# Sign-flipped layer norm with fused scale and bias, transpose-mode turns of the normed tiles, and a separate buffer in the softplus sum

A Trainium2 kernel in raw Bass, reviewed for correctness before it was run.

## The reference

~~~python
import numpy as np
import jax
import jax.numpy as jnp
def _softmax(x, axis=-1):
    return jax.nn.softmax(x, axis=axis)
def _gelu(x):
    return jax.nn.gelu(x, approximate=True)
def _silu(x):
    return jax.nn.silu(x)
def _sigmoid(x):
    return jax.nn.sigmoid(x)
def _layernorm(x, axis=-1, eps=1e-05):
    m = jnp.mean(x, axis=axis, keepdims=True)
    v = jnp.var(x, axis=axis, keepdims=True)
    return (x - m) / jnp.sqrt(v + eps)
def _scatter_add(tgt, idx, src, axis=0):
    return tgt.at[idx].add(src)
def _segment_sum(src, seg, n):
    return jax.ops.segment_sum(src, seg, n)
kernel_name = 'mk_macaron_d1_jaxref_r4_18c11b'
def setup_inputs(seed: int=0):
    np.random.seed(seed)
    _w = jnp.asarray
    def _L0_attn_setup():
        import jax, jax.numpy as jnp
        import numpy as np
        import math
        E, N, K, R = (256, 16, 4, 64)
        B, L = (2, 512)
        key = jax.random.key(seed)
        ks = jax.random.split(key, 8)
        gn = lambda k, sh, sc: jax.random.normal(k, sh, dtype=jnp.float32) * sc
        W_z = gn(ks[0], (E, E), E ** (-0.5))
        W_params = gn(ks[1], (R + 2 * N, E), E ** (-0.5))
        conv_w = gn(ks[2], (E, 1, K), 0.5)
        dt_std = R ** (-0.5) * 0.1
        W_dt = jax.random.uniform(ks[3], (E, R), jnp.float32, -dt_std, dt_std)
        b_dt = jnp.full((E,), math.log(math.expm1(0.001)), dtype=jnp.float32)
        A_log = jnp.tile(jnp.log(jnp.arange(1, N + 1, dtype=jnp.float32))[None, :], (E, 1))
        D = jnp.ones((E,), dtype=jnp.float32)
        W_out = gn(ks[4], (E, E), E ** (-0.5))
        x = jax.random.normal(ks[5], (B, L, E), dtype=jnp.float32)
        return dict(x=x, W_z=W_z, W_params=W_params, conv_w=conv_w, W_dt=W_dt, b_dt=b_dt, A_log=A_log, D=D, W_out=W_out)
    _L0_attn_in = _L0_attn_setup()
    def _L0_ffn_setup():
        import jax, jax.numpy as jnp
        import numpy as np
        DIM = 256
        HIDDEN = 768
        SCALE = 1.0 / 127.0
        def _dequant(w_int, dtype):
            return w_int.astype(dtype) * jnp.asarray(SCALE, dtype)
        key = jax.random.key(seed)
        k_x, k_g, k_u, k_d = jax.random.split(key, 4)
        x = jax.random.normal(k_x, (4, 512, DIM), dtype=jnp.float32)
        w_gate = jax.random.randint(k_g, (HIDDEN, DIM), -127, 128, dtype=jnp.int32)
        w_up = jax.random.randint(k_u, (HIDDEN, DIM), -127, 128, dtype=jnp.int32)
        w_down = jax.random.randint(k_d, (DIM, HIDDEN), -127, 128, dtype=jnp.int32)
        return {'x': x, 'w_gate': w_gate, 'w_up': w_up, 'w_down': w_down}
    _L0_ffn_in = _L0_ffn_setup()
    _d = {'L0_attn_x': _L0_attn_in['x'], 'L0_attn_W_z': _L0_attn_in['W_z'], 'L0_attn_W_params': _L0_attn_in['W_params'], 'L0_attn_conv_w': _L0_attn_in['conv_w'], 'L0_attn_W_dt': _L0_attn_in['W_dt'], 'L0_attn_b_dt': _L0_attn_in['b_dt'], 'L0_attn_A_log': _L0_attn_in['A_log'], 'L0_attn_D': _L0_attn_in['D'], 'L0_attn_W_out': _L0_attn_in['W_out'], 'L0_ffn_w_gate': _L0_ffn_in['w_gate'], 'L0_ffn_w_up': _L0_ffn_in['w_up'], 'L0_ffn_w_down': _L0_ffn_in['w_down']}
    _x0 = _d['L0_attn_x']
    _d['L0_attn_x'] = jax.random.normal(jax.random.fold_in(jax.random.key(seed), 1), (16, 1024, 256), dtype=_x0.dtype)
    del _x0
    return _d
def reference(L0_attn_x, L0_attn_W_z, L0_attn_W_params, L0_attn_conv_w, L0_attn_W_dt, L0_attn_b_dt, L0_attn_A_log, L0_attn_D, L0_attn_W_out, L0_ffn_w_gate, L0_ffn_w_up, L0_ffn_w_down):
    def _L0_attn_ref(x, W_z, W_params, conv_w, W_dt, b_dt, A_log, D, W_out):
        import jax, jax.numpy as jnp
        import numpy as np
        import math
        E, N, K, R = (256, 16, 4, 64)
        B, L = (2, 512)
        b, l, e = x.shape
        n = A_log.shape[1]
        r = W_dt.shape[1]
        k = conv_w.shape[-1]
        z = x @ W_z.T
        params = x @ W_params.T
        dt_unproj = params[..., :r]
        C_proj = params[..., r + n:]
        dt = jax.nn.softplus(dt_unproj @ W_dt.T + b_dt)
        xc = jax.lax.conv_general_dilated(x.transpose(0, 2, 1), conv_w, (1,), [(k - 1, 0)], dimension_numbers=('NCH', 'OIH', 'NCH'), feature_group_count=e)
        u = jax.nn.silu(xc.transpose(0, 2, 1))
        A = -jnp.exp(A_log)
        A_tilde = jnp.exp(dt[..., None] * A[None, None])
        B_tilde = jnp.where(jnp.abs(A)[None, None] < 1e-05, dt[..., None], (A_tilde - 1.0) / (A[None, None] + 1e-10))
        h0 = B_tilde[:, 0] * u[:, 0, :, None]
        def step(h, inp):
            a, bt, uu = inp
            h_new = a * h + bt * uu[..., None]
            return (h_new, h_new)
        xs = (A_tilde[:, :-1].transpose(1, 0, 2, 3), B_tilde[:, :-1].transpose(1, 0, 2, 3), u[:, :-1].transpose(1, 0, 2))
        _, hs = jax.lax.scan(step, h0, xs)
        h = jnp.concatenate([h0[None], hs], axis=0).transpose(1, 0, 2, 3)
        y = jnp.einsum('bln,blen->ble', C_proj, h)
        y_ssm = y + u * D
        y_gated = y_ssm * jax.nn.silu(z)
        return y_gated @ W_out.T
    def _L0_ffn_ref(x, w_gate, w_up, w_down):
        import jax, jax.numpy as jnp
        import numpy as np
        DIM = 256
        HIDDEN = 768
        SCALE = 1.0 / 127.0
        def _dequant(w_int, dtype):
            return w_int.astype(dtype) * jnp.asarray(SCALE, dtype)
        wg = _dequant(w_gate, x.dtype)
        wu = _dequant(w_up, x.dtype)
        wd = _dequant(w_down, x.dtype)
        gate = jnp.einsum('bsd,hd->bsh', x, wg)
        up = jnp.einsum('bsd,hd->bsh', x, wu)
        h = jax.nn.silu(gate) * up
        return jnp.einsum('bsh,dh->bsd', h, wd)
    x = L0_attn_x
    x = x + 0.5 * _L0_ffn_ref(_layernorm(x, axis=-1), L0_ffn_w_gate, L0_ffn_w_up, L0_ffn_w_down)
    x = x + _L0_attn_ref(_layernorm(x, axis=-1), L0_attn_W_z, L0_attn_W_params, L0_attn_conv_w, L0_attn_W_dt, L0_attn_b_dt, L0_attn_A_log, L0_attn_D, L0_attn_W_out)
    x = x + 0.5 * _L0_ffn_ref(_layernorm(x, axis=-1), L0_ffn_w_gate, L0_ffn_w_up, L0_ffn_w_down)
    return x
_drawn_inputs = setup_inputs
def setup_inputs(seed=0):
    import zlib
    import numpy as np
    out = dict(_drawn_inputs(seed))
    spreads = {'L0_attn_b_dt': (-6.907255172729492, 0.6), 'L0_attn_D': (1.0, 0.6)}
    factors = {'L0_attn_W_z': 8.0,
     'L0_attn_W_params': 8.0,
     'L0_attn_conv_w': 8.0,
     'L0_attn_W_dt': 8.0,
     'L0_attn_A_log': 8.0,
     'L0_attn_W_out': 8.0}
    for name, (base, spread) in spreads.items():
        noise = np.random.default_rng([zlib.crc32(name.encode()), seed]).standard_normal(out[name].shape)
        drawn = base * np.exp(spread * noise) if base else spread * noise
        out[name] = jnp.asarray(drawn.astype(out[name].dtype))
    for name, factor in factors.items():
        out[name] = (out[name] * factor).astype(out[name].dtype)
    return out
~~~

## The kernel before

This version passed the check below.

Parts that the change does not touch are left out, as marked.

~~~python
from contextlib import ExitStack
import numpy as np
import concourse.bass as bass
from concourse import mybir
ALU = mybir.AluOpType
ACT = mybir.ActivationFunctionType
AX_X = mybir.AxisListType.X
F32 = mybir.dt.float32
F32R = mybir.dt.float32r
F16 = mybir.dt.float16
I32 = mybir.dt.int32
P = 128
B, L, E = 16, 1024, 256
HID = 768
N, KW, R = 16, 4, 64
EH = E // P
CH = 512
NC = L // CH
TJ = CH // P
HM = HID // P
DECAYS = 5
TERMS = 2
SPREADS = 3
HIDS = 9
SILUS = 4
POOLED = (0, 2, 4)
OWN = (1, 3, 5)
CYCLE, SLOTS = 4, EH * N
RECENT = 8
BANKS = 4
EPS = 1e-5
A_MIN = 1e-5
XS = 1024.0
Q = 127.0
GATE_SCALE = 1.0 / (XS * Q)
H_SCALE = 0.5 / (XS * Q)
OUT_SCALE = 1.0 / Q
C_ROW, ONE_ROW = 64, 96
PROWS = C_ROW + N
ROW = {
# ... lines 41 to 117 left out
HEAD = {
# ... lines 119 to 173 left out
SECOND = {
# ... lines 175 to 217 left out
LATE = {
# ... lines 219 to 239 left out
TAIL = {
# ... lines 241 to 326 left out
class Counts:
# ... lines 328 to 393 left out
    def releaser(job):
        if job[0] == "T":
            return ("Te" if job[1] == 2 else "Tl",) + job[1:4]
        if job[0] == "up":
            return ("sc" if job[4] in POOLED else "sh",) + job[1:]
        return ({"ga": "si", "dn": "rs", "op": "rc", "z": "zs", "pm": "pe", "cv": "us", "dt": "da",
                 "rm": "aj"}[job[0]],) + job[1:]
    def increments(self, ev):
        kind = ev[0]
        if kind == "sj":
            return [("stats", 1)]
        if kind == "ln":
            return [("meanvar", 1), ("turned", 1)]
        if kind == "lr":
            return [("rstd", 2), ("shift", 1)]
        if kind == "Te":
            return [("xhi", EH)] if ev[1] != 2 else []
        if kind == "cm":
            carried = [("carried", 1)] if paired(ev[1]) and ev[3] == 0 else []
            return [("weighted", EH if paired(ev[1]) else 1), ("summed", 1)] + carried
        if kind in ("scan", "ex"):
            return [({"scan": "scanned", "ex": "decay"}[kind], EH if paired(ev[1]) else 1)]
        if kind == "bc":
            return [(f"c_spread{self.number[ev[1:]] % SPREADS}", 16)]
        if kind == "cw":
# ... lines 419 to 429 left out
def macaron_kernel(nc, x, W_z, W_params, conv_w, W_dt, b_dt, A_log, D, W_out, w_gate, w_up, w_down, out):
    K = Counts()
    with ExitStack() as ctx:
        def sb(name, shape, dt=F32):
            return ctx.enter_context(nc.sbuf_tensor(name, shape, dt))
        def sem(name):
            return ctx.enter_context(nc.semaphore(name))
        x_in = sb("x_in", [P, NC * TJ, E])
        x_mid = [sb(f"x_mid{i}", [P, NC * TJ, E]) for i in range(2)]
        x_fin = sb("x_fin", [P, NC * TJ, E])
        normed = [sb(f"normed{i}", [P, TJ, E]) for i in range(2)]
        stats = sb("stats", [P, 2, TJ, 6])
        meanvar = sb("meanvar", [P, 2, TJ, 2])
        rstd = sb("rstd", [P, 2, TJ])
        shift = sb("shift", [P, 2, TJ])
        xt_hi = [sb(f"xt_hi{i}", [P, EH, CH], F16) for i in range(2)]
        xt_lo = [sb(f"xt_lo{i}", [P, EH, CH], F16) for i in range(2)]
        xt = sb("xt", [P, EH, KW - 1 + L])
        du = sb("du", [P, L])
        sil = sb("sil", [P, SILUS, CH])
        hid = sb("hid", [P, HIDS, CH])
        zs = sb("zs", [P, EH, L])
        u = [sb(f"u{i}", [P, EH, 2 + L]) for i in range(2)]
        dt = [sb(f"dt{i}", [P, EH, 1 + L]) for i in range(2)]
        params = sb("params", [P, L])
        ring = sb("ring", [P, DECAYS + TERMS + SPREADS, L])
        decay, cg, spread = ring[:, 0:DECAYS, :], ring[:, DECAYS:DECAYS + TERMS, :], ring[:, DECAYS + TERMS:, :]
        acc = [sb(f"acc{i}", [P, EH, L]) for i in range(2)]
        sp_l = sb("sp_l", [P, 2, CH])
        sp_r = sb("sp_r", [P, 2, CH])
        sp_v = sb("sp_v", [P, 2, CH])
        wg_t = sb("wg_t", [P, EH, HID], F16)
        wu_t = sb("wu_t", [P, EH, HID], F16)
        wd_t = sb("wd_t", [P, HM, E])
        wz_t = sb("wz_t", [P, EH, E])
        wp_t = sb("wp_t", [P, EH, PROWS])
        wdt_t, wrm_t = sb("wdt_t", [P, E]), sb("wrm_t", [P, E])
        wo_t = sb("wo_t", [P, EH, E])
        taps = sb("taps", [P, EH, KW])
        tap_diag = sb("tap_diag", [P, EH, KW, P])
        ident = sb("ident", [P, P])
        neg_ident = sb("neg_ident", [P, P], F16)
        ones = sb("ones", [P, 1])
        minus_half, eps = sb("minus_half", [P, TJ]), sb("eps", [P, TJ])
        a_coef = sb("a_coef", [P, EH, N])
        inv_a = sb("inv_a", [P, EH, N])
        tiny = sb("tiny", [P, EH, N])
        kept = sb("kept", [P, EH, N])
        d_skip = sb("d_skip", [P, EH])
        carry = sb("carry", [P, 2, N, EH, 1])
        flag = sb("flag", [1, 1], I32)
        flag_f = stats[0:1, 0, 0, 0:1]
        inv_a_u = hid[:, 0, 0:EH * PROWS].rearrange("p (h n) -> p h n", h=EH)
        flat = ring[:].rearrange("p s n -> p (s n)").bitcast(I32)
# ... lines 484 to 486 left out
        work = [ctx.enter_context(nc.psum_tensor(f"work{i}", [P, CH], F32)) for i in range(BANKS)]
        g_bank = ctx.enter_context(nc.psum_tensor("g_bank", [P, L], F32))
        du_bank = ctx.enter_context(nc.psum_tensor("du_bank", [P, L], F32))
        c_rows = nc.dram_tensor("c_rows", (2, N, L), F32, kind="Internal").ap()
        ready = [sem(f"bank_ready{i}") for i in range(BANKS)]
        free = [sem(f"bank_free{i}") for i in range(BANKS)]
        S = {s: sem(s) for s in K.total}
# ... lines 494 to 524 left out
        def fin(b):
            return x_in if b == B - 1 else x_fin
        def bank(job):
            return work[K.bank[job]]
        def done(job):
            return ready[K.bank[job]]
        def freed(job):
            return free[K.bank[job]]
        LANDED = 16 * 9
        block = ctx.enter_context(nc.Block())
        @block.sync
        def _(sp):
            def load(bt, c):
                src = x[bt].rearrange("(c j p) e -> c p j e", c=NC, p=P)[c]
                sp.dma_start(x_of(bt)[:, c * TJ:(c + 1) * TJ, :], src).then_inc(S[landed(bt, c)], 16)
            sp.dma_start(a_coef[:], A_log.rearrange("(h p) n -> p h n", p=P)).then_inc(a_landed, 16)
            load(0, 0)
# ... lines 542 to 559 left out
            for ev in K.order:
# ... lines 561 to 585 left out
                elif ev[0] == "st":
                    _, bt, c = ev
                    wait(sp, "free", ("dn", 2, bt, c, 1))
                    dst = out[bt].rearrange("(c j p) e -> c p j e", c=NC, p=P)[c]
                    sp.dma_start(dst, fin(bt)[:, c * TJ:(c + 1) * TJ, :]).then_inc(S[f"st{c}"], 16)
            for c in range(NC):
                sp.wait_ge(S[f"st{c}"], 16 * B)
        @block.tensor
        def _(pe):
            pe.wait_ge(s_ident, 2)
            pe.wait_ge(s_tiny, 1)
            pe.matmul(g_bank[0:1, 0:EH * N], ones[:], tiny[:].rearrange("p h n -> p (h n)"), start=True,
                      stop=True).then_inc(s_flag, 1)
            pe.wait_ge(s_inv, 1)
            for h in range(EH):
                last = pe.transpose(du_bank[0:PROWS, h * P:(h + 1) * P], inv_a_u[:, h, :], ident[:])
            last.then_inc(s_turned, 1)
            def take(job):
                s, n = K.at["free", job]
# ... lines 605 to 608 left out
            for ev in K.order:
                kind = ev[0]
                if kind == "T":
                    wait(pe, "normed", ("lx",) + ev[1:])
                    for h in range(EH):
                        job = ev + (h,)
                        dst = take(job)
                        for j in range(TJ):
                            block = normed[K.at["normed", ("lx",) + ev[1:]][1] % 2][:, j, h * P:(h + 1) * P]
                            if ev[1] == 2:
                                last = pe.transpose(dst[:, j * P:(j + 1) * P], block, ident[:])
                            else:
                                last = pe.matmul(dst[:, j * P:(j + 1) * P], block, ident[:], start=(j == 0),
                                                 stop=(j == TJ - 1))
                        last.then_inc(done(job), 1)
                elif kind == "Ts":
                    hold(pe, s_inv, 2)
                    _, f, bt, c = ev
                    for h in range(EH):
                        wait(pe, "xhi", ("Te",) + ev[1:], less=EH - 1 - h)
                        pe.matmul(bank(("T",) + ev[1:] + (h,))[:], neg_ident[:], xt_hi[c][:, h, :], start=False,
                                  stop=True, skip_group_check=True).then_inc(S["lowered"], 1)
                elif kind in ("ga", "up"):
                    _, f, bt, c, m = ev
                    if m == 0:
                        wait(pe, "free", ("T", 1 if f == 1 else 3, bt, c, EH - 1))
                    hold(pe, s_cast, 1 if kind == "ga" else 2)
                    w, dst = wg_t if kind == "ga" else wu_t, take(ev)
                    for k in range(EH):
                        for i, part_ in enumerate((xt_hi[c], xt_lo[c])):
                            last = pe.matmul(dst[:], w[:, k, m * P:(m + 1) * P], part_[:, k, :],
                                             start=(k == 0 and i == 0), stop=(k == EH - 1 and i == 1))
                    last.then_inc(done(ev), 1)
                elif kind == "dn":
                    _, f, bt, c, jp = ev
# ... lines 644 to 647 left out
                    for j in range(2):
                        t = (2 * jp + j) * P
                        for m in range(HM):
                            last = pe.matmul(dst[:, j * E:(j + 1) * E], hid[:, K.unit[f, bt, c, m] % HIDS, t:t + P],
                                             wd_t[:, m, :], start=(m == 0), stop=(m == HM - 1))
                    last.then_inc(done(ev), 1)
                elif kind == "op":
                    _, bt, jp = ev
                    wait(pe, "gated", ("gate", bt, piece(bt, EH - 1, jp // 2)))
                    dst = take(ev)
                    for j in range(2):
                        t = (2 * jp + j) * P
                        for h in range(EH):
                            last = pe.matmul(dst[:, j * E:(j + 1) * E], acc[bt % 2][:, h, t:t + P], wo_t[:, h, :],
                                             start=(h == 0), stop=(h == EH - 1))
                    last.then_inc(done(ev), 1)
                elif kind == "z":
                    _, bt, h, c = ev
                    dst = take(ev)
                    for k in range(EH):
                        last = pe.matmul(dst[:], wz_t[:, k, h * P:(h + 1) * P],
                                         xt[:, k, KW - 1 + c * CH:KW - 1 + (c + 1) * CH],
                                         start=(k == 0), stop=(k == EH - 1))
                    last.then_inc(done(ev), 1)
                elif kind == "pm":
                    _, bt, c = ev
# ... lines 674 to 678 left out
                    for k in range(EH):
                        last = pe.matmul(dst[0:PROWS, :], wp_t[:, k, :],
                                         xt[:, k, KW - 1 + c * CH:KW - 1 + (c + 1) * CH],
                                         start=(k == 0), stop=(k == EH - 1))
                    last.then_inc(done(ev), 1)
                elif kind == "cv":
                    _, bt, h, c = ev
                    hold(pe, s_cast, 4)
                    dst = take(ev)
                    for k in range(KW):
                        last = pe.matmul(dst[:], tap_diag[:, h, k, :], xt[:, h, k + c * CH:k + (c + 1) * CH],
                                         start=(k == 0), stop=(k == KW - 1))
                    last.then_inc(done(ev), 1)
                elif kind == "dt":
                    _, bt, h, c = ev
                    wait(pe, "free", ("pm", bt, c))
                    dst = take(ev)
                    pe.matmul(dst[:], wdt_t[:, h * P:(h + 1) * P], params[:, c * CH:(c + 1) * CH],
                              start=True, stop=True).then_inc(done(ev), 1)
                elif kind == "rm":
                    _, bt, h, c = ev
# ... lines 700 to 702 left out
                    pe.matmul(dst[:], wrm_t[:, h * P:(h + 1) * P], params[:, c * CH:(c + 1) * CH],
                              start=True, stop=True).then_inc(done(ev), 1)
        @block.scalar
        def _(act):
# ... lines 707 to 712 left out
                    nc.scalar.preload_act_table_set(name)
                    table = name
            for ev in K.order:
                kind = ev[0]
                if kind == "lx":
                    _, f, bt, c = ev
                    slot = K.at["normed", ev][1] % 2
                    src = {1: x_of(bt), 2: x_mid[bt % 2], 3: fin(bt)}[f]
                    wait(act, "shift", ("lr",) + ev[1:])
                    wait(act, "ready", K.was[ev])
                    for j in range(TJ):
                        last = nc.scalar.activation(normed[slot][:, j, :], src[:, c * TJ + j, :], ACT.Identity,
                                                    bias=shift[:, slot, j:j + 1], scale=rstd[:, slot, j:j + 1])
                    last.then_inc(S["normed"], 1)
                elif kind == "Te":
                    _, f, bt, c = ev
                    if (f, bt, c) == (1, 0, 0):
                        for dst, src, landed in ((wg_t, st_g, g_landed), (wu_t, st_u, u_landed)):
                            act.wait_ge(landed, 16)
                            nc.scalar.activation(dst[:], src, ACT.Copy).then_inc(s_cast, 1)
                    elif (f, bt, c) == (1, 0, 1):
                        act.wait_ge(d_landed, 16)
                        nc.scalar.activation(wd_t[:], st_d, ACT.Copy).then_inc(s_cast, 1)
                    elif (f, bt, c) == (2, 0, 0):
                        act.wait_ge(w_landed, LANDED)
                        for k in range(EH * KW):
                            last = nc.scalar.activation(tap_diag[:, k // KW, k % KW, :], ident[:], ACT.Identity,
                                                        scale=taps[:, k // KW, k % KW:k % KW + 1])
                        last.then_inc(s_cast, 1)
                    for h in range(EH):
                        job = ("T", f, bt, c, h)
                        wait(act, "ready", job)
                        if f == 2:
                            if h == 0:
                                wait(act, "ready", ("z", bt - 1, EH - 1, NC - 1))
                            nc.scalar.activation(xt[:, h, KW - 1 + c * CH:KW - 1 + (c + 1) * CH], bank(job)[:],
                                                 ACT.Copy).then_inc(freed(job), 1)
                        else:
                            if h == 0:
                                wait(act, "ready", K.was["T", f, bt, c])
                            nc.scalar.activation(xt_hi[c][:, h, :], bank(job)[:], ACT.Copy, scale=XS).then_inc(S["xhi"], 1)
                elif kind == "Tl":
                    _, f, bt, c = ev
                    for h in range(EH):
                        wait(act, "lowered", ("Ts",) + ev[1:], less=EH - 1 - h)
                        job = ("T",) + ev[1:] + (h,)
                        nc.scalar.activation(xt_lo[c][:, h, :], bank(job)[:], ACT.Copy, scale=XS).then_inc(freed(job), 1)
                elif kind == "si":
                    load("silu_and_others")
                    job = ("ga",) + ev[1:]
                    wait(act, "ready", job)
                    before = K.prev["silu", ev]
                    if len(before) >= SILUS:
                        was = before[-SILUS][1:]
                        if was[-1] in POOLED:
                            wait(act, "product", ("hp",) + was)
                        else:
                            wait(act, "free", ("up",) + was)
                    nc.scalar.activation(sil[:, K.at["silu", ev][1] % SILUS, :], bank(job)[:], ACT.Silu,
                                         scale=GATE_SCALE).then_inc(freed(job), 1)
                elif kind == "sc":
                    job = ("up",) + ev[1:]
# ... lines 775 to 777 left out
                    nc.scalar.activation(hid[:, K.unit[ev[1:]] % HIDS, :], bank(job)[:], ACT.Copy,
                                         scale=H_SCALE).then_inc(freed(job), 1)
                elif kind == "rs" and ev[1] == 1:
                    _, f, bt, c, jp = ev
# ... lines 782 to 785 left out
                    nc.scalar.activation(x_mid[bt % 2][:, t, :].rearrange("p j e -> p (j e)"), bank(job)[:], ACT.Copy,
                                         scale=OUT_SCALE).then_inc(freed(job), 1)
                elif kind == "rc":
                    _, bt, jp = ev
# ... lines 790 to 795 left out
                    nc.scalar.activation(fin(bt)[:, 2 * jp:2 * jp + 2, :].rearrange("p j e -> p (j e)"), bank(job)[:],
                                         ACT.Copy).then_inc(freed(job), 1)
                elif kind == "zs":
                    load("silu_and_others")
# ... lines 800 to 802 left out
                    wait(act, "gated", ("gate", bt - 1, piece(bt - 1, h, c)))
                    nc.scalar.activation(zs[:, h, c * CH:(c + 1) * CH], bank(job)[:], ACT.Silu).then_inc(freed(job), 1)
                elif kind == "us":
                    load("silu_and_others")
# ... lines 807 to 813 left out
                    nc.scalar.activation(u[bt % 2][:, h, 2 + c * CH:2 + (c + 1) * CH], bank(job)[:],
                                         ACT.Silu).then_inc(freed(job), 1)
                elif kind == "u0":
                    _, bt = ev
                    for h in range(EH):
                        wait(act, "free", ("cv", bt, h, 0))
                    nc.scalar.activation(u[bt % 2][:, :, 1:2], u[bt % 2][:, :, 2:3], ACT.Copy).then_inc(S["u_first"], 1)
                elif kind == "dt0":
                    _, bt = ev
                    wait(act, "sp_sum", ("dp", bt, EH - 1, 0 if paired(bt) else NC - 1))
                    nc.scalar.activation(dt[bt % 2][:, :, 0:1], dt[bt % 2][:, :, 1:2], ACT.Copy).then_inc(S["dt_first"], 1)
                elif kind == "pe":
                    _, bt, c = ev
# ... lines 827 to 832 left out
                    t = slice(c * CH, (c + 1) * CH)
                    nc.scalar.activation(params[0:PROWS, t], bank(job)[0:PROWS, :], ACT.Copy).then_inc(freed(job), 1)
                elif kind == "da":
                    load("natural_log_exp_and_others")
# ... lines 837 to 840 left out
                    y = dt[bt % 2][:, h, 1 + c * CH:1 + (c + 1) * CH]
                    nc.scalar.activation(y, bank(job)[:], ACT.Abs).then_inc(S["sp_exp"], 1)
                    wait(act, "sp_sum", ("dp", bt, h - 1, c) if h else ("dp", bt - 1, EH - 1, c))
                    nc.scalar.activation(sp_r[:, c, :], bank(job)[:], ACT.Relu).then_inc(freed(job), 1)
                    wait(act, "sp_exp", ev, less=1)
                    nc.scalar.activation(y, y, ACT.Exp, scale=-1.0).then_inc(S["sp_exp"], 1)
                elif kind == "dl":
                    load("natural_log_exp_and_others")
                    _, bt, h, c = ev
                    wait(act, "sp_exp", ("da", bt, h, c))
                    wait(act, "sp_sum", ("dp", bt, h - 1, c) if h else ("dp", bt - 1, EH - 1, c))
                    nc.scalar.activation(sp_l[:, c, :], dt[bt % 2][:, h, 1 + c * CH:1 + (c + 1) * CH], ACT.Copy,
                                         bias=1.0).then_inc(S["sp_ln"], 1)
                    wait(act, "sp_ln", ev, less=2)
                    nc.scalar.activation(sp_v[:, c, :], sp_l[:, c, :], ACT.Copy, bias=-1.0).then_inc(S["sp_ln"], 1)
                    wait(act, "sp_ln", ev, less=1)
                    nc.scalar.activation(sp_l[:, c, :], sp_l[:, c, :], ACT.Ln).then_inc(S["sp_ln"], 1)
                elif kind == "db":
                    _, bt, p = ev
                    hold(act, s_kept, 1)
                    wait(act, "scanned", ("scan", bt, N - 1, p - 1) if p else ("scan", bt - 1, N - 1, EH - 1))
                    wait(act, "du", ("d", bt, p))
                    nc.scalar.activation(du_bank[:], du[:], ACT.Copy).then_inc(S["du_in"], 1)
                elif kind == "ex":
                    load("natural_log_exp_and_others")
# ... lines 866 to 870 left out
                    elif s == 0 and paired(bt):
                        for h in range(EH):
                            wait(act, "sp_sum", ("dp", bt, h, p))
                    before = K.prev["decay", ev]
                    if len(before) >= DECAYS:
                        wait(act, "scanned", ("scan",) + before[-DECAYS][1:])
                    d = decay[:, K.number[ev[1:]] % DECAYS, :]
                    for h in range(EH) if paired(bt) else (p,):
                        dst, t = (halves(d)[:, h, :], slice(p * CH, (p + 1) * CH)) if paired(bt) else (d, slice(0, L))
                        nc.scalar.activation(dst, dt[bt % 2][:, h, t], ACT.Exp,
                                             scale=a_coef[:, h, s:s + 1]).then_inc(S["decay"], 1)
        @block.gpsimd
        def _(pool):
            nc.gpsimd.memset(ident[:], 0.0).then_inc(s_ident, 1)
            pool.wait_ge(s_ident, 1)
            nc.gpsimd.affine_select(out=ident[:], in_=ident[:], compare_op=ALU.not_equal, fill=1.0, base=0,
                                    pattern=[[-1, P]], channel_multiplier=1).then_inc(s_ident, 1)
            pool.wait_ge(s_pads, 1)
            for ev in K.order:
                kind = ev[0]
                if kind == "lr":
                    _, f, bt, c = ev
                    slot = K.at["shift", ev][1] % 2
                    was = K.prev["rstd", ev]
                    if len(was) >= 2:
                        wait(pool, "normed", ("lx",) + was[-2][1:])
                    wait(pool, "meanvar", ("ln",) + ev[1:])
                    r = rstd[:, slot, :]
                    nc.gpsimd.tensor_tensor(r, meanvar[:, slot, :, 1], eps[:], ALU.add).then_inc(S["rstd"], 1)
                    wait(pool, "rstd", ev, less=1)
                    nc.gpsimd.tensor_tensor(r, r, minus_half[:], ALU.pow).then_inc(S["rstd"], 1)
                    wait(pool, "rstd", ev)
                    wait(pool, "turned", ("ln",) + ev[1:])
                    nc.gpsimd.tensor_tensor(shift[:, slot, :], shift[:, slot, :], r, ALU.mult).then_inc(S["shift"], 1)
                elif kind == "dp":
                    _, bt, h, c = ev
                    y = dt[bt % 2][:, h, 1 + c * CH:1 + (c + 1) * CH]
                    wait(pool, "sp_ln", ("dl", bt, h, c))
                    nc.gpsimd.tensor_tensor(sp_l[:, c, :], sp_l[:, c, :], sp_v[:, c, :],
                                            ALU.subtract).then_inc(S["sp_sum"], 1)
                    wait(pool, "sp_sum", ev, less=2)
                    nc.gpsimd.tensor_tensor(y, sp_l[:, c, :], y, ALU.add).then_inc(S["sp_sum"], 1)
                    wait(pool, "sp_sum", ev, less=1)
                    nc.gpsimd.tensor_tensor(y, sp_r[:, c, :], y, ALU.add).then_inc(S["sp_sum"], 1)
                elif kind == "hp":
                    _, f, bt, c, m = ev
                    v = hid[:, K.unit[ev[1:]] % HIDS, :]
                    wait(pool, "free", ("up",) + ev[1:])
                    wait(pool, "free", ("ga",) + ev[1:])
                    k = K.at["silu", ("si",) + ev[1:]][1] % SILUS
                    nc.gpsimd.tensor_tensor(v, v, sil[:, k, :], ALU.mult).then_inc(S["product"], 1)
                elif kind == "rp":
                    _, bt, c, jp = ev
                    t = slice(c * TJ + 2 * jp, c * TJ + 2 * jp + 2)
                    wait(pool, "free", ("dn", 1, bt, c, jp))
                    wait(pool, landed(bt, c), ("ld", bt, c))
                    v = x_mid[bt % 2][:, t, :].rearrange("p j e -> p (j e)")
                    nc.gpsimd.tensor_tensor(v, v, x_of(bt)[:, t, :].rearrange("p j e -> p (j e)"),
                                            ALU.add).then_inc(S["mid_added"], 1)
                elif kind == "ra":
                    _, bt, jp = ev
                    t = slice(2 * jp, 2 * jp + 2)
                    wait(pool, "free", ("op", bt, jp))
                    v = fin(bt)[:, t, :].rearrange("p j e -> p (j e)")
                    nc.gpsimd.tensor_tensor(v, v, x_mid[bt % 2][:, t, :].rearrange("p j e -> p (j e)"),
                                            ALU.add).then_inc(S["fin_added"], 1)
                elif kind == "gate":
                    _, bt, p = ev
                    wait(pool, "summed", ("cm", bt, N - 1, p))
                    for k in range(NC):
                        wait(pool, "free", ("z", bt, k, p) if paired(bt) else ("z", bt, p, k))
                    v = part(bt, p, acc[bt % 2])
                    nc.gpsimd.tensor_tensor(v, v, part(bt, p, zs), ALU.mult).then_inc(S["gated"], 1)
                elif kind == "cm":
                    _, bt, s, p = ev
                    wait(pool, "weighted", ev)
                    if s == 0:
                        for k in range(EH):
                            wait(pool, "free", ("rm", bt, k, p) if paired(bt) else ("rm", bt, p, k))
                    wait_before(pool, "summed", ev, 1)
                    v = part(bt, p, acc[bt % 2])
                    nc.gpsimd.tensor_tensor(v, v, shaped(bt, cg[:, K.number[ev[1:]] % TERMS, :]),
                                            ALU.add).then_inc(S["summed"], 1)
                elif kind == "d":
                    _, bt, p = ev
                    if p == 0:
                        wait(pool, "u_first", ("u0", bt))
                    elif paired(bt):
                        for h in range(EH):
                            wait(pool, "free", ("cv", bt, h, p))
                    wait(pool, "du_in", ("db", bt, p - 1) if p else ("db", bt - 1, EH - 1))
                    v = u[bt % 2]
                    nc.gpsimd.tensor_tensor(shaped(bt, du[:]), part(bt, p, v, 1), part(bt, p, v),
                                            ALU.subtract).then_inc(S["du"], 1)
        @block.vector
        def _(dve):
            own = 0
            def then(ins):
                nonlocal own
                own += 1
                ins.then_inc(w_set, 1)
                dve.wait_ge(w_set, own)
            for t in (wdt_t[R:P, :], wrm_t[:], xt[:, :, 0:KW - 1], u[0][:, :, 0:1], u[1][:, :, 0:1]):
                nc.vector.memset(t, 0.0)
            nc.vector.memset(minus_half[:], -0.5)
            nc.vector.memset(eps[:], EPS)
            then(nc.vector.memset(params[R:P, :], 0.0))
            nc.vector.memset(params[ONE_ROW:ONE_ROW + 1, :], 1.0).then_inc(s_pads, 1)
            then(nc.vector.memset(inv_a_u, 0.0))
            then(nc.vector.memset(ones[:], 1.0))
            dve.wait_ge(s_exp, 1)
            nc.vector.tensor_scalar(tiny[:], a_coef[:], A_MIN, None, ALU.is_lt).then_inc(s_tiny, 1)
            dve.wait_ge(s_tiny, 1)
            nc.vector.tensor_scalar(a_coef[:], a_coef[:], -1.0, None, ALU.mult).then_inc(s_set, 1)
            dve.wait_ge(s_set, 1)
            then(nc.vector.tensor_scalar(kept[:], tiny[:], -1.0, 1.0, ALU.mult, ALU.add))
            then(nc.vector.scalar_tensor_tensor(inv_a[:], a_coef[:], 1e-10, kept[:], ALU.add, ALU.mult))
            then(nc.vector.tensor_tensor(inv_a[:], inv_a[:], tiny[:], ALU.subtract))
            then(nc.vector.reciprocal(inv_a[:], inv_a[:]))
            then(nc.vector.tensor_tensor(inv_a[:], inv_a[:], kept[:], ALU.mult))
            nc.vector.tensor_copy(inv_a_u[:, :, C_ROW:C_ROW + N], inv_a[:]).then_inc(s_inv, 1)
            dve.wait_ge(s_inv, 1)
            then(nc.vector.tensor_tensor(inv_a[:], inv_a[:], tiny[:], ALU.add))
            dve.wait_ge(s_ident, 2)
            nc.vector.tensor_scalar(neg_ident[:], ident[:], -1.0 / XS, None, ALU.mult).then_inc(s_inv, 1)
            dve.wait_ge(s_flag, 1)
            nc.vector.tensor_reduce(flag_f, g_bank[0:1, 0:EH * N], AX_X, ALU.add).then_inc(s_flag, 1)
            dve.wait_ge(s_flag, 2)
            nc.vector.tensor_copy(flag[:], flag_f).then_inc(s_flag, 1)
            def norm(ev):
                if ev[0] == "sj":
                    _, f, bt, c, j = ev
                    unit = ("ln", f, bt, c)
                    slot = K.at["meanvar", unit][1] % 2
                    src = {1: x_of(bt), 2: x_mid[bt % 2], 3: fin(bt)}[f]
                    if f == 1:
                        wait(dve, landed(bt, c), ("ld", bt, c))
# ... lines 1008 to 1010 left out
                        wait(dve, "fin_added", ("ra", bt, 2 * c + j // 2))
                    before = K.prev["meanvar", unit]
                    if len(before) >= 2:
                        wait(dve, "meanvar", before[-2])
                    nc.vector.bn_stats(stats[:, slot, j, :], src[:, c * TJ + j, :]).then_inc(S["stats"], 1)
                elif ev[0] == "ln":
                    slot = K.at["meanvar", ev][1] % 2
                    wait(dve, "stats", ("sj",) + ev[1:] + (TJ - 1,))
                    before = K.prev["meanvar", ev]
                    if len(before) >= 2:
                        wait(dve, "normed", ("lx",) + before[-2][1:])
                    for j in range(TJ):
                        last = nc.vector.bn_aggr(meanvar[:, slot, j, :], stats[:, slot, j, :])
                    last.then_inc(S["meanvar"], 1)
                    wait(dve, "meanvar", ev)
                    nc.vector.tensor_scalar(shift[:, slot, :], meanvar[:, slot, :, 0], -1.0, None,
                                            ALU.mult).then_inc(S["turned"], 1)
            for ev in K.order:
                if ev[0] in ("sj", "ln") and ev[1:3] == (1, 0):
                    norm(ev)
            dve.wait_ge(s_turned, 1)
            nc.vector.tensor_copy(wrm_t[C_ROW:C_ROW + N, :], du_bank[C_ROW:C_ROW + N, 0:E]).then_inc(s_kept, 1)
            dve.wait_ge(s_flag, 3)
            n_tiny = dve.value_load(flag[0:1, 0:1])
            def program(with_tiny):
                fixes = 0
                def fixed(ins):
                    nonlocal fixes
                    fixes += 1
                    ins.then_inc(s_fix, 1)
                seen.update({key: 0 for key in seen if key[0] is dve})
                for ev in K.order:
# ... lines 1043 to 1046 left out
                    elif kind == "sh":
# ... lines 1048 to 1053 left out
                        nc.vector.scalar_tensor_tensor(hid[:, i, :], sil[:, K.at["silu", silu][1] % SILUS, :], H_SCALE,
                                                       bank(job)[:], ALU.mult, ALU.mult).then_inc(freed(job), 1)
                    elif kind == "rs" and ev[1] == 2:
                        _, f, bt, c, jp = ev
# ... lines 1058 to 1060 left out
                        wait(dve, "ready", job)
                        nc.vector.scalar_tensor_tensor(v, bank(job)[:], OUT_SCALE, v, ALU.mult, ALU.add).then_inc(freed(job), 1)
                    elif kind == "ai":
                        _, bt, h, c = ev
# ... lines 1065 to 1070 left out
                        nc.vector.tensor_tensor(bank(job)[:], bank(job)[:], u[bt % 2][:, h, 1 + c * CH:1 + (c + 1) * CH],
                                                ALU.mult).then_inc(S["times_u"], 1)
                    elif kind == "aj":
                        _, bt, h, c = ev
                        job = ("rm",) + ev[1:]
                        wait(dve, "times_u", ("ai",) + ev[1:])
                        nc.vector.scalar_tensor_tensor(acc[bt % 2][:, h, c * CH:(c + 1) * CH],
                                                       u[bt % 2][:, h, 2 + c * CH:2 + (c + 1) * CH], d_skip[:, h:h + 1],
                                                       bank(job)[:], ALU.mult, ALU.subtract).then_inc(freed(job), 1)
                    elif kind == "scan":
                        _, bt, s, p = ev
# ... lines 1082 to 1092 left out
                        for h in range(EH) if pair else (p,):
# ... lines 1094 to 1117 left out
                            dve.wait_ge(s_fix, fixes)
                            nc.vector.tensor_tensor(g, g, v_h, ALU.add).then_inc(S["scanned"], 1)
                    elif kind == "cm":
                        _, bt, s, p = ev
# ... lines 1122 to 1144 left out
INS = ("L0_attn_x", "L0_attn_W_z", "L0_attn_W_params", "L0_attn_conv_w", "L0_attn_W_dt", "L0_attn_b_dt", "L0_attn_A_log",
       "L0_attn_D", "L0_attn_W_out", "L0_ffn_w_gate", "L0_ffn_w_up", "L0_ffn_w_down")
TURNED = ("L0_attn_W_z", "L0_attn_W_params", "L0_attn_W_dt", "L0_attn_W_out", "L0_ffn_w_gate", "L0_ffn_w_up", "L0_ffn_w_down")
def kernel(**inputs):
# ... lines 1149 to 1152 left out
    for name in INS:
        a = np.ascontiguousarray(inputs[name].T if name in TURNED else inputs[name])
        arrays[name] = a
        args.append(nc.dram_tensor(name, a.shape, mybir.dt.from_np(a.dtype), kind="ExternalInput").ap())
    out = nc.dram_tensor("out", (B, L, E), F32, kind="ExternalOutput").ap()
# ... lines 1158 to 1160 left out
~~~

## The change

The layer norm drops its extra VectorE negation. A constant -1 sits beside mean and variance, so one GpSimd multiply by rstd yields both mean·rstd and -rstd, and ScalarE writes the negated normed tile. The sign is undone for free by negative scales when the transposed banks are copied out, and the identity used for the fp16 low part turns positive. The fp32 turns now run in TensorE's transpose mode instead of as full matmuls, and the softplus sum keeps its intermediate in `sp_v` rather than updating `dt` in place.

~~~diff
--- before.py
+++ after.py
@@ -402,9 +402,9 @@
         kind = ev[0]
         if kind == "sj":
             return [("stats", 1)]
         if kind == "ln":
-            return [("meanvar", 1), ("turned", 1)]
+            return [("meanvar", 1)]
         if kind == "lr":
             return [("rstd", 2), ("shift", 1)]
         if kind == "Te":
             return [("xhi", EH)] if ev[1] != 2 else []
@@ -438,11 +438,11 @@
         x_mid = [sb(f"x_mid{i}", [P, NC * TJ, E]) for i in range(2)]
         x_fin = sb("x_fin", [P, NC * TJ, E])
         normed = [sb(f"normed{i}", [P, TJ, E]) for i in range(2)]
         stats = sb("stats", [P, 2, TJ, 6])
-        meanvar = sb("meanvar", [P, 2, TJ, 2])
+        meanvar = sb("meanvar", [P, 2, TJ, 3])
         rstd = sb("rstd", [P, 2, TJ])
-        shift = sb("shift", [P, 2, TJ])
+        affine = sb("affine", [P, 2, TJ, 2])
         xt_hi = [sb(f"xt_hi{i}", [P, EH, CH], F16) for i in range(2)]
         xt_lo = [sb(f"xt_lo{i}", [P, EH, CH], F16) for i in range(2)]
         xt = sb("xt", [P, EH, KW - 1 + L])
         du = sb("du", [P, L])
@@ -467,9 +467,9 @@
         wo_t = sb("wo_t", [P, EH, E])
         taps = sb("taps", [P, EH, KW])
         tap_diag = sb("tap_diag", [P, EH, KW, P])
         ident = sb("ident", [P, P])
-        neg_ident = sb("neg_ident", [P, P], F16)
+        part_ident = sb("part_ident", [P, P], F16)
         ones = sb("ones", [P, 1])
         minus_half, eps = sb("minus_half", [P, TJ]), sb("eps", [P, TJ])
         a_coef = sb("a_coef", [P, EH, N])
         inv_a = sb("inv_a", [P, EH, N])
@@ -618,16 +618,16 @@
                             if ev[1] == 2:
                                 last = pe.transpose(dst[:, j * P:(j + 1) * P], block, ident[:])
                             else:
                                 last = pe.matmul(dst[:, j * P:(j + 1) * P], block, ident[:], start=(j == 0),
-                                                 stop=(j == TJ - 1))
+                                                 stop=(j == TJ - 1), is_transpose=True)
                         last.then_inc(done(job), 1)
                 elif kind == "Ts":
                     hold(pe, s_inv, 2)
                     _, f, bt, c = ev
                     for h in range(EH):
                         wait(pe, "xhi", ("Te",) + ev[1:], less=EH - 1 - h)
-                        pe.matmul(bank(("T",) + ev[1:] + (h,))[:], neg_ident[:], xt_hi[c][:, h, :], start=False,
+                        pe.matmul(bank(("T",) + ev[1:] + (h,))[:], part_ident[:], xt_hi[c][:, h, :], start=False,
                                   stop=True, skip_group_check=True).then_inc(S["lowered"], 1)
                 elif kind in ("ga", "up"):
                     _, f, bt, c, m = ev
                     if m == 0:
@@ -721,9 +721,9 @@
                     wait(act, "shift", ("lr",) + ev[1:])
                     wait(act, "ready", K.was[ev])
                     for j in range(TJ):
                         last = nc.scalar.activation(normed[slot][:, j, :], src[:, c * TJ + j, :], ACT.Identity,
-                                                    bias=shift[:, slot, j:j + 1], scale=rstd[:, slot, j:j + 1])
+                                                    bias=affine[:, slot, j, 0:1], scale=affine[:, slot, j, 1:2])
                     last.then_inc(S["normed"], 1)
                 elif kind == "Te":
                     _, f, bt, c = ev
                     if (f, bt, c) == (1, 0, 0):
@@ -745,19 +745,19 @@
                         if f == 2:
                             if h == 0:
                                 wait(act, "ready", ("z", bt - 1, EH - 1, NC - 1))
                             nc.scalar.activation(xt[:, h, KW - 1 + c * CH:KW - 1 + (c + 1) * CH], bank(job)[:],
-                                                 ACT.Copy).then_inc(freed(job), 1)
+                                                 ACT.Copy, scale=-1.0).then_inc(freed(job), 1)
                         else:
                             if h == 0:
                                 wait(act, "ready", K.was["T", f, bt, c])
-                            nc.scalar.activation(xt_hi[c][:, h, :], bank(job)[:], ACT.Copy, scale=XS).then_inc(S["xhi"], 1)
+                            nc.scalar.activation(xt_hi[c][:, h, :], bank(job)[:], ACT.Copy, scale=-XS).then_inc(S["xhi"], 1)
                 elif kind == "Tl":
                     _, f, bt, c = ev
                     for h in range(EH):
                         wait(act, "lowered", ("Ts",) + ev[1:], less=EH - 1 - h)
                         job = ("T",) + ev[1:] + (h,)
-                        nc.scalar.activation(xt_lo[c][:, h, :], bank(job)[:], ACT.Copy, scale=XS).then_inc(freed(job), 1)
+                        nc.scalar.activation(xt_lo[c][:, h, :], bank(job)[:], ACT.Copy, scale=-XS).then_inc(freed(job), 1)
                 elif kind == "si":
                     load("silu_and_others")
                     job = ("ga",) + ev[1:]
                     wait(act, "ready", job)
@@ -899,20 +899,21 @@
                     nc.gpsimd.tensor_tensor(r, meanvar[:, slot, :, 1], eps[:], ALU.add).then_inc(S["rstd"], 1)
                     wait(pool, "rstd", ev, less=1)
                     nc.gpsimd.tensor_tensor(r, r, minus_half[:], ALU.pow).then_inc(S["rstd"], 1)
                     wait(pool, "rstd", ev)
-                    wait(pool, "turned", ("ln",) + ev[1:])
-                    nc.gpsimd.tensor_tensor(shift[:, slot, :], shift[:, slot, :], r, ALU.mult).then_inc(S["shift"], 1)
+                    nc.gpsimd.tensor_tensor(affine[:, slot, :, :], meanvar[:, slot, :, 0:3:2],
+                                            rstd[:, slot, :].unsqueeze(2).to_broadcast([P, TJ, 2]),
+                                            ALU.mult).then_inc(S["shift"], 1)
                 elif kind == "dp":
                     _, bt, h, c = ev
                     y = dt[bt % 2][:, h, 1 + c * CH:1 + (c + 1) * CH]
                     wait(pool, "sp_ln", ("dl", bt, h, c))
                     nc.gpsimd.tensor_tensor(sp_l[:, c, :], sp_l[:, c, :], sp_v[:, c, :],
                                             ALU.subtract).then_inc(S["sp_sum"], 1)
                     wait(pool, "sp_sum", ev, less=2)
-                    nc.gpsimd.tensor_tensor(y, sp_l[:, c, :], y, ALU.add).then_inc(S["sp_sum"], 1)
+                    nc.gpsimd.tensor_tensor(sp_v[:, c, :], sp_l[:, c, :], y, ALU.add).then_inc(S["sp_sum"], 1)
                     wait(pool, "sp_sum", ev, less=1)
-                    nc.gpsimd.tensor_tensor(y, sp_r[:, c, :], y, ALU.add).then_inc(S["sp_sum"], 1)
+                    nc.gpsimd.tensor_tensor(y, sp_r[:, c, :], sp_v[:, c, :], ALU.add).then_inc(S["sp_sum"], 1)
                 elif kind == "hp":
                     _, f, bt, c, m = ev
                     v = hid[:, K.unit[ev[1:]] % HIDS, :]
                     wait(pool, "free", ("up",) + ev[1:])
@@ -973,8 +974,9 @@
             for t in (wdt_t[R:P, :], wrm_t[:], xt[:, :, 0:KW - 1], u[0][:, :, 0:1], u[1][:, :, 0:1]):
                 nc.vector.memset(t, 0.0)
             nc.vector.memset(minus_half[:], -0.5)
             nc.vector.memset(eps[:], EPS)
+            nc.vector.memset(meanvar[:, :, :, 2:3], -1.0)
             then(nc.vector.memset(params[R:P, :], 0.0))
             nc.vector.memset(params[ONE_ROW:ONE_ROW + 1, :], 1.0).then_inc(s_pads, 1)
             then(nc.vector.memset(inv_a_u, 0.0))
             then(nc.vector.memset(ones[:], 1.0))
@@ -991,9 +993,9 @@
             nc.vector.tensor_copy(inv_a_u[:, :, C_ROW:C_ROW + N], inv_a[:]).then_inc(s_inv, 1)
             dve.wait_ge(s_inv, 1)
             then(nc.vector.tensor_tensor(inv_a[:], inv_a[:], tiny[:], ALU.add))
             dve.wait_ge(s_ident, 2)
-            nc.vector.tensor_scalar(neg_ident[:], ident[:], -1.0 / XS, None, ALU.mult).then_inc(s_inv, 1)
+            nc.vector.tensor_scalar(part_ident[:], ident[:], 1.0 / XS, None, ALU.mult).then_inc(s_inv, 1)
             dve.wait_ge(s_flag, 1)
             nc.vector.tensor_reduce(flag_f, g_bank[0:1, 0:EH * N], AX_X, ALU.add).then_inc(s_flag, 1)
             dve.wait_ge(s_flag, 2)
             nc.vector.tensor_copy(flag[:], flag_f).then_inc(s_flag, 1)
@@ -1019,13 +1021,10 @@
                     before = K.prev["meanvar", ev]
                     if len(before) >= 2:
                         wait(dve, "normed", ("lx",) + before[-2][1:])
                     for j in range(TJ):
-                        last = nc.vector.bn_aggr(meanvar[:, slot, j, :], stats[:, slot, j, :])
+                        last = nc.vector.bn_aggr(meanvar[:, slot, j, 0:2], stats[:, slot, j, :])
                     last.then_inc(S["meanvar"], 1)
-                    wait(dve, "meanvar", ev)
-                    nc.vector.tensor_scalar(shift[:, slot, :], meanvar[:, slot, :, 0], -1.0, None,
-                                            ALU.mult).then_inc(S["turned"], 1)
             for ev in K.order:
                 if ev[0] in ("sj", "ln") and ev[1:3] == (1, 0):
                     norm(ev)
             dve.wait_ge(s_turned, 1)
~~~

## The check

The check is the build for the chip, then a run in the instruction-level simulator with its race detector on. The run must end, and the outputs must be finite and agree with the reference within bounds. The ways it can end:

A. it passes
B. a data race: two accesses to the same memory (SBUF, PSUM or DRAM) that nothing orders, a PSUM bank conflict among them
C. a semaphore race: a wait that different increments can meet, or an increment or clear that is not ordered with a wait and can change what the wait sees
D. deadlock or hang: instructions wait on each other for ever, whether the build finds the cycle, the simulator stops, or the run times out
E. NaN or inf turns up in an output or on the way
F. wrong values: finite, but they differ from the reference by more than the check allows
G. a read of memory that was never written or still holds another tile's data, or an access out of bounds
H. the build refuses the kernel: no space, an operand or instruction that the hardware rules do not allow, or a check of the builder such as low-precision accumulation
I. the chip stops the program with an error

## The review, before the run

**Transpose mode under accumulation (least trusted).** For f = 1 and 3 the four blocks of a bank are written with `start=(j == 0), stop=(j == TJ - 1), is_transpose=True`. `Ts` then adds to all 512 columns with `start=False`.
- Block 0 clears the bank's written bits. Blocks 1 to 3 find their columns clear and overwrite them.
- `Ts` adds only if the transposes set the bits. The Trainium skill's PSUM page says an fp32 transpose sets them, and that only 1- or 2-byte transposes do not and clear the bank each time. `normed`, `ident` and `work` are all fp32.
- If the simulator left the bits clear, `Ts` would store hi/XS. Then lo would be -hi, the projections would collapse, and the result would be finite but wrong.
- Operand order matches `pe.transpose(dst, block, ident)`, which the f = 2 path already uses.

**Signs.**
- `normed` = x·(-rstd) + mean·rstd = -n, where n is the true normed value.
- `Te` with `scale=-XS` gives hi = fp16(1024·n).
- `part_ident` is +1/1024, exact in fp16, so the bank becomes -n + hi/1024.
- `Tl` with `scale=-XS` gives 1024·n - hi, the same low part as before.
- For f = 2, `ACT.Copy, scale=-1.0` restores n in `xt`. Every visible reader of the T banks is adjusted.

**`meanvar`.** Columns 0:2 come from `bn_aggr`. Column 2 is set once by `nc.vector.memset(meanvar[:, :, :, 2:3], -1.0)`.
- That memset precedes the `params` memset that raises `s_pads`, and GpSimd starts its loop after `pool.wait_ge(s_pads, 1)`. `eps` and `minus_half` already rely on the same ordering.
- The third `lr` operation now reads the mean directly, and the earlier `wait(pool, "meanvar", ("ln",) + ev[1:])` covers it.
- VectorE overwrites a slot only after `normed` of `before[-2]`. That `lx` waited for `shift`, so GpSimd's last read of the slot is done.

**`affine` and `rstd`.**
- There are two slots, and reuse is guarded by the wait for `normed` of `was[-2]`. ScalarE reads `affine` only after `wait(act, "shift", ...)`.
- `rstd` is now private to GpSimd, and `wait(pool, "rstd", ev)` with both increments counted precedes its read.

**Semaphore counts.** `ln` makes one `meanvar` increment and no `turned` increment. The table entry, the VectorE increment and the GpSimd wait are all removed together. `lr` still makes two `rstd` and one `shift` increment. `s_turned` is a different semaphore and keeps its wait.

**Removed VectorE self-wait.** It ordered the dropped negation after `bn_aggr`. Reuse of `stats` still has its own `wait(dve, "meanvar", before[-2])`. The `flag_f` alias in slot 0 is still read earlier in VectorE order than the norms.

**Softplus.**
- The second operation writes `sp_v` after `less=2` proves the first one has read it. The third reads `sp_v` after `less=1`.
- ScalarE rewrites `sp_v` in `dl` only after the full `sp_sum` of the previous `dp` on that c. That count includes the third operation.
- The additions have the same order and the same values.

**Shapes.**
- `meanvar[:, slot, :, 0:3:2]` is [P, 4, 2] and picks elements 0 and 2. The `rstd` broadcast and the `affine` output are also [P, 4, 2].
- Scale and bias operands are [P, 1]. The `bn_aggr` output stays two wide.
- A strided slice that rounded its length down would be refused at build. Nothing shown suggests this.

**Space.** `meanvar` grows by 32 bytes per partition, and `affine` is 32 bytes larger than `shift`. The visible tensors come to about 227.9 kB of 229,376 bytes, so memory is tight. The 64 extra bytes still fit with ordinary padding. PSUM is unchanged.

**Numerics.** Transpose mode moves fp32 without rounding, and negation is exact.

The remaining doubt is how the tool treats an fp32 transpose inside an accumulation group.

Chances: A 83%, B 2%, C 1%, D 1%, E 1%, F 6%, G 1%, H 4%, I 1%.

Forecast: A.

## The result

The version passed the check. It also gave the right result on a Trainium2 chip.

## Why

**Transposes inside an accumulation group.** For f = 1 and 3 a bank takes four blocks with `start=(j == 0), stop=(j == TJ - 1), is_transpose=True`. `Ts` then adds to all 512 columns with `start=False`.
- Block 0 clears the bank's written bits. Blocks 1 to 3 find their own columns clear and overwrite them. `Ts` adds only where the transposes set the bits.
- The Trainium skill's PSUM page (PSUM — Partial Sum Buffer) reports that an fp32 transpose sets them on trn2, while 1- and 2-byte transposes do not. `normed`, `ident` and `work` are fp32.
- The passing run supports this. With the bits clear, the bank would hold hi/1024 alone, `Tl` would give -hi, and hi + lo would cancel in every `ga` and `up` matmul.
- A small slip would be `start=True` on every block. On the chip each start would clear the bits of the earlier blocks, so `Ts` would overwrite three of the four (not run).
- fp16 tiles would be a second slip, by the same page (not run).

**The sign.**
- `lx` writes x·(-rstd) + mean·rstd, which is -n, where n is the true normed value.
- `Te` with `scale=-XS` gives hi = fp16(1024·n).
- `part_ident` holds +1/1024, so the bank becomes -n + hi/1024. `Tl` with `scale=-XS` gives 1024·n - hi, as before.
- For f = 2 one `scale=-1.0` restores n in `xt`.
- Leaving `part_ident` negative would make the low part about 2·1024·n instead of a small residue (not run).

**The packed multiply.** `meanvar[:, slot, :, 0:3:2]` picks the mean and the constant -1, and the result fills `affine` as (bias, scale).
- The constant survives because `bn_aggr` writes only `meanvar[:, slot, j, 0:2]`.
- Its memset comes before the `params` memset that `then` waits for, and so before the increment of `s_pads`. GpSimd enters its loop after `pool.wait_ge(s_pads, 1)`.
- GpSimd reads the mean after `wait(pool, "meanvar", ("ln",) + ev[1:])`, and `rstd` after `wait(pool, "rstd", ev)`.
- ScalarE reads `affine` after its `shift` wait. GpSimd rewrites a slot only after `normed` of `was[-2]`.
- VectorE rewrites `meanvar` only after `normed` of `before[-2]`. That `lx` waited for `shift`, so the multiply had finished reading the mean.

**Counts.** `turned` goes from the table, the VectorE increment and the GpSimd wait together. `lr` still gives two `rstd` increments and one `shift`. A GpSimd wait left behind together with the table entry would have had no increment to meet it (not run).

**Softplus sum.** The first addition, the second operation of `dp`, now writes `sp_v`, which the subtraction read.
- `wait(pool, "sp_sum", ev, less=2)` puts the write after that read.
- `less=1` puts the third operation after the write.
- `dl` waits for the previous `dp` of the same c before it fills `sp_l`, and it fills `sp_v` after that, so `sp_v` is free by then.

**Not settled.** No run isolates any one of these edits. Whether the change is faster is not shown.

## On a chip

A simulator pass shows that the simulator's model of the written bits lets `Ts` add onto fp32 transposes, and leaves open whether silicon sets the bits in the same way. The reported right result on a Trainium2 chip answers that for this kernel, though it does not show how other shapes or dtypes behave. This rests on the flags in the code and on that reported run.

## The review in hindsight

The forecast was right. The deciding step was under "Transpose mode under accumulation": it checked that `normed`, `ident` and `work` are all fp32, and so placed the transposes on the side that sets the written bits. It also worked out what clear bits would have produced, which makes the passing run informative. The sign algebra and the slot waits were each closed by a line.

One step is weak. The review says the tensors come to "about 227.9 kB of 229,376 bytes". 229,376 bytes is the full 224 KiB, while the Trainium skill's SBUF page (SBUF — State Buffer) gives about 208 KiB usable after the DMA-descriptor scratch. The visible tensors already exceed 208 KiB, so the chosen limit needed a reason. The version before passed with only 64 bytes less in these tensors, so more than 208 KiB was evidently usable. The tally of the new version is also nearer 228.0 kB, which does not alter the outcome.

## What to carry to other kernels

When a matmul against an identity becomes a transpose and a later matmul adds onto the same bank, check the element size and the start flag of every block: on trn2 an fp32 transpose sets the written bits, and a 1- or 2-byte one does not. When a sign is moved through a pipeline, follow it to every reader, including the matmul that subtracts a rounded part. When a counted semaphore is dropped, remove its table entry, its increments and its waits together, and find another wait for each access it used to order.
